# A change to a kernel

A Trainium2 kernel in raw Bass. Each change is traced through the code before it is run; then its result is given, and at the end why.

## The inputs

From the reference program:

~~~python
kernel_name = 'mk_decoder_postln_d1_seqx_r4_5c9d6a'
~~~

The reference program's inputs, by name, type and shape:

~~~text
x: float32 [16, 256, 256]
ctx_1024: float32 [16, 77, 256]
L0_attn_W_qkv: float32 [256, 768]
L0_attn_W_out: float32 [256, 256]
L0_xattn_Wq: float32 [256, 256]
L0_xattn_bq: float32 [256]
L0_xattn_Wk: float32 [256, 256]
L0_xattn_bk: float32 [256]
L0_xattn_Wv: float32 [256, 256]
L0_xattn_bv: float32 [256]
L0_xattn_Wo: float32 [256, 256]
L0_xattn_bo: float32 [256]
L0_ffn_router_w: float32 [256, 14]
L0_ffn_w1: float32 [14, 256, 512]
L0_ffn_b1: float32 [14, 512]
L0_ffn_w2: float32 [14, 512, 256]
L0_ffn_b2: float32 [14, 256]
~~~

## The kernel

This version passes the check below. Parts that the changes do not touch are left out, as marked.

~~~python
from contextlib import ExitStack
import concourse.bass as bass
import numpy as np
from concourse import mybir
P = 128
F32 = mybir.dt.float32
U32 = mybir.dt.uint32
I32 = mybir.dt.int32
ALU = mybir.AluOpType
ACT = mybir.ActivationFunctionType
AX = mybir.AxisListType.X
EPS = 1e-5
class Signal:
    def __init__(self, sem, per, unit=1):
        self.sem, self.per, self.unit = sem, per, unit
    def at(self, b, k=None):
        k = self.per - 1 if k is None else k
        return (b * self.per + (k + 1)) * self.unit
def wait(eng, sig, b, k=None):
    if isinstance(b, int) and b < 0:
        return
    eng.wait_ge(sig.sem, sig.at(b, k))
def decoder_layer(nc, x, ctx_in, w_qkv, w_out, wq, bq, wk, bk, wv, bv, wo, bo, router_w, w1, b1, w2, b2, out):
    B, S, D = x.shape
    K2 = ctx_in.shape[1]
    E, _, F = w1.shape
    H = 16
    DH = D // H
    SEG = 128
    NSEG = S // SEG
    KEYS = SEG // 2
    KC = D // P
    FC = F // P
    HH = H // KC
    NT = B * S // P
    TPB = S // P
    NTILE = NT + E - 1
    SCALE = float(DH) ** -0.5
    CH = -(-HH * K2 // P)
    LASTROWS = HH * K2 - (CH - 1) * P
    G0 = [min(c * P // (2 * K2), HH // 2 - 2) for c in range(CH)]
    assert (KC, NSEG, TPB, HH, DH, SEG // 2 * HH) == (2, 2, 2, 8, 16, 512) and 4 * K2 <= 512
    for g in range(HH // 2):
        lo, hi = 2 * g * K2 // P, (2 * (g + 1) * K2 - 1) // P
        assert hi == lo + 1 and all(0 <= g - G0[c] <= 1 for c in (lo, hi))
    with ExitStack() as top:
        def alloc(stack, name, shape, dt=F32):
            return stack.enter_context(nc.sbuf_tensor(name, shape, dt))
        def psum(name, shape):
            return top.enter_context(nc.psum_tensor(name, shape, F32))
        def signal(name, per, unit=1):
            return Signal(top.enter_context(nc.semaphore(name)), per, unit)
        ps_s = psum("ps_s", [P, 2, 512])
        ps_t = psum("ps_t", [P, 2, 512])
        ps_m = psum("ps_m", [P, 2, 512])
        ps_or = psum("ps_or", [P, 2, 512])
        ps_o, ps_r = ps_or[:, 0, :], ps_or[:, 1, :]
        w1s = alloc(top, "w1s", [P, E, KC, F])
        w2s = alloc(top, "w2s", [P, E, FC, D])
        logits = alloc(top, "logits", [P, NT, E])
        ident = alloc(top, "ident", [P, P])
        ones = alloc(top, "ones", [P, P])
        b1t = alloc(top, "b1t", [P, E * FC])
        eps = alloc(top, "eps", [P, 1])
        neg_half = alloc(top, "neg_half", [P, 1])
        with ExitStack() as part1:
            def sb1(name, shape, dt=F32):
                return alloc(part1, name, shape, dt)
            wqkv_s = sb1("wqkv_s", [P, KC, 3 * D])
            wout_s = sb1("wout_s", [P, KC, D])
            wT = sb1("wT", [P, 4, KC, D])
            router_s = sb1("router_s", [P, KC, E])
            bq_s = sb1("bq_s", [P, KC])
            bk_s = sb1("bk_s", [P, KC])
            bv_s = sb1("bv_s", [P, KC])
            bo_s = sb1("bo_s", [P, D])
            kmask = sb1("kmask", [P, HH])
            vmask = sb1("vmask", [P, CH, 64])
            xs = sb1("xs", [P, TPB, D])
            xres = sb1("xres", [P, TPB, D])
            xT = sb1("xT", [P, KC, S])
            xkT = sb1("xkT", [P, KC, NSEG, 2, KEYS])
            qT = sb1("qT", [P, KC, S])
            kT = sb1("kT", [P, KC, NSEG, KEYS])
            kblk = sb1("kblk", [P, KC, NSEG, HH, KEYS])
            vA = sb1("vA", [P, NSEG, D])
            prob = sb1("prob", [P, 2, 1024])
            probT = sb1("probT", [P, 2, 1024])
            mx = sb1("mx", [P, 2, H])
            den = sb1("den", [P, 2, H])
            rden = sb1("rden", [P, 2, H])
            rden_s = sb1("rden_s", [P, 2, H, DH])
            r_s = sb1("r_s", [P, 2 * P])
# ... lines 94 to 104 left out
            x1r = sb1("x1r", [P, TPB, D])
            x1T = sb1("x1T", [P, KC, S])
            qxT = sb1("qxT", [P, KC, S])
            ctx_s = sb1("ctx_s", [P, D])
# ... lines 109 to 112 left out
            x2s = sb1("x2s", [P, TPB, D])
            x2T = sb1("x2T", [P, KC, S])
        w_raw = [prob, probT]
        NG = NT * E
        XR = 4
        with ExitStack() as part2:
            def sb2(name, shape, dt=F32):
                return alloc(part2, name, shape, dt)
# ... lines 121 to 166 left out
        x2_dram = nc.dram_tensor("x2_rows", (B * S, D), F32, kind="Internal").ap()
# ... lines 168 to 179 left out
        UN = {"a": 2, "x": 4}
# ... lines 181 to 193 left out
        JN = {"xT": 2, "q": 2, "k": 1, "v": 2, "oa": 2, "x1T": 2, "ctxT": 1, "kx": 1, "qx": 2, "vx": 3, "ox": 2,
              "x2T": 2, "rt": 2}
        computed = {j: signal(f"computed_{j}", n) for j, n in JN.items()}
        taken = {j: signal(f"taken_{j}", n) for j, n in JN.items()}
# ... lines 198 to 208 left out
            part1_signals += group.values()
        pool2 = signal("pool2", 1)
        dve2 = signal("dve2", 1)
        exp2_done = signal("exp2_done", 1)
        counts_done = signal("counts_done", 1)
        hot_done = signal("hot_done", 1)
        entry_done = signal("entry_done", 1)
        hot_used = signal("hot_used", 1)
        table_done = signal("table_done", 1)
        table_ready = signal("table_ready", 1)
        f_names = ("idx_g_made", "idx_s_made", "xgT_done", "xgT_copied", "h_done", "h_copied", "hT_done", "gelu_done", "y_done",
                   "bias_added", "res_done", "st3_done", "mv3_done", "ve3_done", "rs3_done", "ln3_done")
        f = {n: signal(n, 1) for n in f_names}
        gathered = [signal(f"gathered{m}", 1, 16) for m in range(XR)]
        b2_loaded = [signal(f"b2_loaded{m}", 1, 16) for m in range(XR)]
        stored = [signal(f"stored{m}", 1, 16) for m in range(XR)]
        def wait_ring(eng, ring, g, m, behind=0):
            wait(eng, ring[(m - behind) % XR], g + (m - behind) // XR)
        def exists(b):
            return not isinstance(b, int) or 0 <= b < B
        JOBS = [
            [("ctxT", 0, 2), ("ox", 0, 3), ("kx", 0, 2), ("x1T", 1, 2)],
            [("qx", 0, 2), ("qx", 1, 2)],
            [("ox", 1, 3), ("vx", 0, 2), ("vx", 1, 2), ("vx", 2, 2)],
            [("oa", 0, 1), ("x2T", 0, 3), ("xT", 0, 0), ("xT", 1, 0), ("rt", 0, 3)],
            [("oa", 1, 1), ("q", 0, 0), ("q", 1, 0), ("k", 0, 0)],
            [("x2T", 1, 3), ("v", 0, 0), ("v", 1, 0), ("x1T", 0, 1), ("rt", 1, 3)],
        ]
        FLAT = [j for step in JOBS for j in step]
        assert len(FLAT) % 2 == 0
        UNITS = [("a", 0), ("a", 1), ("x", 0), ("x", 1), ("x", 2), ("x", 3)]
        LAG = {"a": 1, "x": 2}
        LAST_LAG = 3
        FIRST_FULL = LAST_LAG + 1
        def job_before(n, i):
            for back in range(2, 4 * len(FLAT), 2):
                m, it = (n - back) % len(FLAT), i + (n - back) // len(FLAT)
                if exists(it - FLAT[m][2]):
                    return FLAT[m][0], FLAT[m][1], it - FLAT[m][2]
            return None
        def unit_at(n, i):
            it = i + n // 6
            kind, k = UNITS[n % 6]
            return kind, k, it - LAG[kind], (n % 6) % 2
        def unit_before(n, i, by):
            for back in range(by, 24, by):
                u = unit_at(n - back, i)
                if exists(u[2]):
                    return u[:3]
            return None
        def wait_for(eng, signals, event):
            if event is not None:
                wait(eng, signals[event[0]], event[2], event[1])
        def bank_of(n):
            return ps_m[:, n % 2, 0:256]
        def jobs_of(step, i):
            start = sum(len(s) for s in JOBS[:step])
            for n, (job, k, lag) in enumerate(JOBS[step], start):
                if exists(i - lag):
                    yield n, job, k, i - lag
        block = top.enter_context(nc.Block())
        DVE_LEXP, DVE_ONEHOT, POOL2 = 3, 7, 4
        out_rows = out.rearrange("b s d -> (b s) d")
        def tail_of_part1(eng):
            for sig in part1_signals:
                wait(eng, sig, B - 1)
        N_LOADS = 12
        def for_tiles(eng, one, extra):
            first, last = 2 * XR, (NTILE - 2) // XR * XR
            for j in range(first):
                one(j, j // XR, j % XR)
            with eng.Fori(first // XR, last // XR) as g:
                for m in range(XR):
                    one(g * XR + m, g, m)
            for j in range(last, NTILE + extra):
                one(j, j // XR, j % XR)
        def loop_batches(eng, iteration):
            for i in range(FIRST_FULL):
                iteration(eng, i)
            with eng.Fori(FIRST_FULL, B) as i:
                iteration(eng, i)
            for i in range(B, B + LAST_LAG):
                iteration(eng, i)
        def settled(eng):
            eng.sem_inc(carried.sem, 1)
        def sp_iteration(sp, i):
            p, a, c, z = i, i - 1, i - 2, i - 3
            if exists(a):
                wait(sp, taken["oa"], a - 1, 1)
                sp.dma_start(xres[:], x_tiles(a)).then_inc(xres_loaded.sem, 16)
                wait(sp, computed["ctxT"], a - 1)
                sp.dma_start(ctx_s[0:K2, :], row_of(ctx_in, a)).then_inc(ctx_loaded.sem, 16)
            if exists(z):
                wait(sp, ln_done[2], z, 0)
                sp.dma_start(x2_tile(z, 0), x2s[:, 0, :]).then_inc(x2_stored[0].sem, 16)
                wait(sp, ln_done[2], z, 1)
                sp.dma_start(x2_tile(z, 1), x2s[:, 1, :]).then_inc(x2_stored[1].sem, 16)
            if not isinstance(i, int) or i < B - 1:
                wait(sp, computed["xT"], p)
                sp.dma_start(xs[:], x_tiles(p + 1)).then_inc(x_loaded.sem, 16)
        def row_of(t, b):
            if isinstance(b, int):
                return t[b]
            return t[bass.ds(b, 1)].rearrange("a s d -> (a s) d")
        def x_tiles(b):
            return row_of(x, b).rearrange("(t p) d -> p t d", p=P)
        def x2_tile(b, t):
            v = x2_dram.rearrange("(b t p) d -> b t p d", t=TPB, p=P)
            if isinstance(b, int):
                return v[b, t]
            return v[bass.ds(b, 1), t].rearrange("a p d -> (a p) d")
        def load_experts(sp, e):
            if isinstance(e, int):
                d1, d2, s1, s2 = w1s[:, e], w2s[:, e], w1[e], w2[e]
            else:
                d1 = w1s[:, bass.ds(e, 1)].rearrange("p a c f -> p (a c) f")
                d2 = w2s[:, bass.ds(e, 1)].rearrange("p a c f -> p (a c) f")
                s1 = w1[bass.ds(e, 1)].rearrange("a d f -> (a d) f")
                s2 = w2[bass.ds(e, 1)].rearrange("a d f -> (a d) f")
            sp.dma_start(d1, s1.rearrange("(c p) f -> p c f", p=P)).then_inc(experts_loaded.sem, 16)
            sp.dma_start(d2, s2.rearrange("(c p) d -> p c d", p=P)).then_inc(experts_loaded.sem, 16)
        @block.sync
        def _(sp):
            def load(dst, src):
                sp.dma_start(dst, src).then_inc(w_loaded.sem, 16)
            sp.dma_start(xs[:], x_tiles(0)).then_inc(x_loaded.sem, 16)
            load(wqkv_s[:], w_qkv.rearrange("(c p) n -> p c n", p=P))
            for n, w in enumerate((wq, wk, wv, wo)):
                raw = w_raw[n // 2][:, n % 2, 0:KC * D].rearrange("p (c d) -> p c d", c=KC)
                load(raw, w.rearrange("(c p) d -> p c d", p=P))
            load(wout_s[:], w_out.rearrange("(c p) n -> p c n", p=P))
            load(router_s[:], router_w.rearrange("(c p) n -> p c n", p=P))
            for dst, src in ((bq_s, bq), (bk_s, bk), (bv_s, bv)):
                with nc.allow_non_contiguous_dma("a bias of 256 values, by partition"):
                    load(dst[:], src.rearrange("(c p) -> p c", p=P))
            load(bo_s[:], bo.rearrange("(a d) -> a d", a=1).to_broadcast([P, D]))
            load(oTa[0:E * FC, 0, 0:P], b1.rearrange("e (c p) -> (e c) p", p=P))
            early = E - (B - 1 - FIRST_FULL)
            for i in range(FIRST_FULL):
                sp_iteration(sp, i)
                if i < early:
                    load_experts(sp, i)
            with sp.Fori(FIRST_FULL, B - 1) as i:
                sp_iteration(sp, i)
                load_experts(sp, i - (FIRST_FULL - early))
            for i in range(B - 1, B + LAST_LAG):
                sp_iteration(sp, i)
            sp.wait_ge(table_ready.sem, 2)
            def b2_load(j, g, m):
                e = sp.value_load(e_i[0:1, j:j + 1] if isinstance(j, int) else e_i[0:1, bass.ds(j, 1)],
                                  min_val=0, max_val=E - 1)
                wait(sp, f["bias_added"], j - XR)
                src = b2[bass.ds(e, 1), :].to_broadcast([P, D])
                sp.dma_start(b2r[:, m, :], src).then_inc(b2_loaded[m].sem, 16)
            for_tiles(sp, b2_load, 0)
        def transpose(dst, src):
            return nc.tensor.transpose(dst, src, ident[:])
        def pe_scores(pe, n, i):
            kind, k, b, par = unit_at(n, i)
            if not exists(b):
                return
            wait_for(pe, sub_done, unit_before(n, i, 1))
            if kind == "a":
                wait(pe, taken["q"], b)
                wait(pe, kblk_made, b)
                for h in range(KC):
                    last = nc.tensor.matmul(ps_s[:, h, :], qT[:, h, k * SEG:(k + 1) * SEG],
                                            kblk[:, h, k].rearrange("p h k -> p (h k)"), start=True, stop=True)
            else:
                wait(pe, taken["qx"], b)
                wait(pe, kxblk_made, b)
                t, h = k // 2, k % 2
                for q in range(2):
                    last = nc.tensor.matmul(ps_s[:, q, 0:4 * K2], qxT[:, h, t * P:(t + 1) * P],
                                            kxblk[:, h, 4 * q:4 * q + 4].rearrange("p h k -> p (h k)"),
                                            start=True, stop=True)
            last.then_inc(sc_done[kind].sem, 1)
        def pe_probT(pe, n, i):
            kind, k, b, par = unit_at(n, i)
            if not exists(b):
                return
            wait(pe, exp_done[kind], b, k)
            wait_for(pe, pT_copied, unit_before(n, i, 1))
            width = H * KEYS if kind == "a" else HH * K2
            for c in range(-(-width // P)):
                cols = min(P, width - c * P)
                last = transpose(ps_t[0:cols, c // 4, (c % 4) * P:(c % 4) * P + P],
                                 prob[:, par, c * P:c * P + cols])
            last.then_inc(pT_done[kind].sem, 1)
        def pe_attend(pe, n, i):
            kind, k, b, par = unit_at(n, i)
            if not exists(b):
                return
            wait_for(pe, norm_done, unit_before(n, i, 1))
            wait(pe, spread_done[kind], b, k)
            for h in range(KC if kind == "a" else 1):
                last = transpose(ps_r[:, h * P:(h + 1) * P],
                                 rden_s[:, par, h * HH:(h + 1) * HH].rearrange("p h d -> p (h d)"))
            last.then_inc(r_done[kind].sem, 1)
            wait(pe, pT_copied[kind], b, k)
            if kind == "a":
                wait(pe, taken["v"], b)
                for pair in range(H // 2):
                    g, h = pair % 4, pair // 4
                    last = nc.tensor.matmul(ps_o[32 * g:32 * g + 32, h * P:(h + 1) * P],
                                            vA[:, k, 32 * pair:32 * pair + 32],
                                            probT[:, par, pair * P:(pair + 1) * P], start=True, stop=True)
            else:
                wait(pe, taken["vx"], b)
                h = k % 2
                for part in range(2):
                    for g in range(HH // 2):
                        c = 2 * g * K2 // P + part
                        rows = LASTROWS if c == CH - 1 else P
                        off = 32 * (g - G0[c])
                        last = nc.tensor.matmul(ps_o[32 * g:32 * g + 32, 0:P], vX[0:rows, c, h, off:off + 32],
                                                probT[0:rows, par, c * P:(c + 1) * P],
                                                start=(part == 0), stop=(part == 1))
            last.then_inc(pv_done[kind].sem, 1)
        def pe_job(pe, n, job, k, b, i):
            dst = bank_of(n)
            wait_for(pe, taken, job_before(n, i))
            def project(lhs, rhs, dst=dst, width=D):
                for c in range(KC):
                    last = nc.tensor.matmul(dst[:, 0:width], lhs(c), rhs(c), start=(c == 0), stop=(c == KC - 1))
                return last
            cols = slice(k * P, (k + 1) * P)
            if job == "xT":
                wait(pe, x_loaded, b)
                for c in range(KC):
                    last = transpose(dst[:, c * P:(c + 1) * P], xs[:, k, c * P:(c + 1) * P])
            elif job == "x1T":
                wait(pe, ln_done[1], b, k)
                for c in range(KC):
                    last = transpose(dst[:, c * P:(c + 1) * P], x1[:, k, c * P:(c + 1) * P])
            elif job == "x2T":
                wait(pe, ln_done[2], b, k)
                for c in range(KC):
                    last = transpose(dst[:, c * P:(c + 1) * P], x2s[:, k, c * P:(c + 1) * P])
            elif job == "ctxT":
                wait(pe, ctx_loaded, b)
                for c in range(KC):
                    last = nc.tensor.transpose(dst[:, c * P:c * P + K2], ctx_s[0:K2, c * P:(c + 1) * P],
                                               ident[0:K2, 0:K2])
            elif job == "q":
                wait(pe, taken["xT"], b)
                last = project(lambda c: wqkv_s[:, c, cols], lambda c: xT[:, c, :])
            elif job == "k":
                for h in range(KC):
                    last = project(lambda c: wqkv_s[:, c, D + h * P:D + (h + 1) * P],
                                   lambda c: xkT[:, c, :, 0, :], dst[:, h * P:], P)
            elif job == "v":
                wait(pe, taken["xT"], b)
                last = project(lambda c: xkT[:, c, k].rearrange("p w k -> p (w k)"),
                               lambda c: wqkv_s[:, c, 2 * D:3 * D])
            elif job == "oa":
                wait(pe, norm_done["a"], b, k)
                last = project(lambda c: oTa[:, c, cols], lambda c: wout_s[:, c, :])
            elif job == "qx":
                wait(pe, taken["x1T"], b)
                last = project(lambda c: wT[:, 0, c, cols], lambda c: x1T[:, c, :])
            elif job == "kx":
                wait(pe, taken["ctxT"], b)
                for h in range(KC):
                    last = project(lambda c: wT[:, 1, c, h * P:(h + 1) * P],
                                   lambda c: ctxT3[:, c].rearrange("p r k -> p (r k)")[:, 0:P], dst[:, h * P:], P)
            elif job == "vx":
                wait(pe, taken["ctxT"], b)
                for m, ch in enumerate(range(2 * k, min(2 * k + 2, CH))):
                    off = ch * P % K2
                    last = project(
                        lambda c: ctxT3[:, c].rearrange("p r k -> p (r k)")[:, off:off + P],
                        lambda c: wT[:, 2, c].rearrange("p (h j) -> p h j", h=KC)[:, :, 32 * G0[ch]:32 * G0[ch] + 64],
                        dst[:, m * P:], P)
            elif job == "ox":
                wait(pe, norm_done["x"], b, 2 * k + 1)
                last = project(lambda c: oTx[:, c, cols], lambda c: wT[:, 3, c, :])
            elif job == "rt":
                wait(pe, taken["x2T"], b, k)
                last = project(lambda c: x2T[:, c, cols], lambda c: router_s[:, c, :], dst, E)
            last.then_inc(computed[job].sem, 1)
        def pe_iteration(pe, i):
            for s in range(6):
                pe_scores(pe, s, i)
                pe_probT(pe, s - 1, i)
                pe_attend(pe, s - 2, i)
                for n, job, k, b in jobs_of(s, i):
                    pe_job(pe, n, job, k, b, i)
        @block.tensor
        def _(pe):
            pe.wait_ge(w_loaded.sem, 16 * N_LOADS)
            pe.wait_ge(consts_ready.sem, 1)
            for n in range(4):
                raw = w_raw[n // 2][:, n % 2, 0:KC * D].rearrange("p (c d) -> p c d", c=KC)
                ps = (ps_s, ps_t)[n // 2][:, n % 2, :]
                for c in range(KC):
                    for r in range(KC):
                        last = transpose(ps[:, c * D + r * P:c * D + (r + 1) * P], raw[:, r, c * P:(c + 1) * P])
            nc.tensor.transpose(ps_o[:, 0:E * FC], oTa[0:E * FC, 0, 0:P],
                                ident[0:E * FC, 0:E * FC]).then_inc(wT_ready.sem, 1)
            pe.wait_ge(wT_drained.sem, 1)
            for c in range(KC):
                last = nc.tensor.matmul(ps_m[:, 0, 0:D], bv_s[:, c:c + 1].to_broadcast([P, P]), wT[:, 3, c, :],
                                        start=(c == 0), stop=(c == KC - 1))
            last.then_inc(wT_ready.sem, 1)
            pe.wait_ge(bo_ready.sem, 1)
            loop_batches(pe, pe_iteration)
            pe.wait_ge(pool2.sem, POOL2)
            pe.wait_ge(dve2.sem, DVE_ONEHOT)
            hot = onehot[:].rearrange("p t e -> p (t e)")
            nc.tensor.matmul(ps_s[:, 0, 0:NG], tri[:], hot, start=True, stop=True)
            nc.tensor.matmul(ps_s[:, 1, 0:NG], ones[:], hot, start=True, stop=True).then_inc(counts_done.sem, 1)
            pe.wait_ge(entry_done.sem, 1)
            for t in range(NT):
# ... lines 523 to 528 left out
            def gathered_rows(j, g, m):
                wait_ring(pe, gathered, g, m)
                wait(pe, f["xgT_copied"], j - 2)
                for c in range(KC):
                    last = transpose(ps_or[:, m % 2, c * P:(c + 1) * P], xg[:, m, c * P:(c + 1) * P])
                last.then_inc(f["xgT_done"].sem, 1)
            def expert_of(j):
                return pe.value_load(e_i[0:1, j:j + 1] if isinstance(j, int) else e_i[0:1, bass.ds(j, 1)],
                                     min_val=0, max_val=E - 1)
            def one(j, g, m):
                if not isinstance(j, int) or 1 <= j <= NTILE:
                    wait(pe, f["h_copied"], j - 1)
                    wait(pe, f["gelu_done"], j - 3)
# ... lines 542 to 544 left out
                    last.then_inc(f["hT_done"].sem, 1)
                if not isinstance(j, int) or j < NTILE:
                    e = expert_of(j)
                    wait(pe, f["xgT_copied"], j)
# ... lines 549 to 553 left out
                    last.then_inc(f["h_done"].sem, 1)
                if not isinstance(j, int) or j + 1 < NTILE:
                    gathered_rows(j + 1, g + (m + 1) // XR, (m + 1) % XR)
                if not isinstance(j, int) or 1 <= j <= NTILE:
# ... lines 558 to 566 left out
            for_tiles(pe, one, 1)
        def act_probT(act, n, i):
            kind, k, b, par = unit_at(n, i)
            if not exists(b):
                return
            wait(act, pT_done[kind], b, k)
            wait_for(act, pv_done, unit_before(n, i, 2))
            if kind == "a":
                last = nc.scalar.copy(probT[:, par, :], ps_t[:].rearrange("p b n -> p (b n)"))
            else:
                nc.scalar.copy(probT[:, par, 0:512], ps_t[:, 0, :])
                last = nc.scalar.copy(probT[0:LASTROWS, par, 512:640], ps_t[0:LASTROWS, 1, 0:P])
            last.then_inc(pT_copied[kind].sem, 1)
        def act_spread(act, n, i):
            kind, k, b, par = unit_at(n, i)
            if not exists(b):
                return
            heads = H if kind == "a" else HH
            wait(act, rec_done[kind], b, k)
            wait_for(act, r_done, unit_before(n, i, 2))
            nc.scalar.copy(rden_s[:, par, 0:heads],
                           rden[:, par, 0:heads, None].to_broadcast([P, heads, DH])).then_inc(
                               spread_done[kind].sem, 1)
        def act_rden(act, n, i):
            kind, k, b, par = unit_at(n, i)
            if not exists(b):
                return
            wait(act, r_done[kind], b, k)
            wait_for(act, norm_done, unit_before(n, i, 1))
            width = KC * P if kind == "a" else P
            nc.scalar.copy(r_s[:, 0:width], ps_r[:, 0:width]).then_inc(r_copied[kind].sem, 1)
        def act_exp(act, n, i):
            kind, k, b, par = unit_at(n, i)
            if not exists(b):
                return
            width = H * KEYS if kind == "a" else HH * K2
            wait(act, sub_done[kind], b, k)
            nc.scalar.activation(prob[:, par, 0:width], prob[:, par, 0:width], ACT.Exp,
                                 scale=SCALE).then_inc(exp_done[kind].sem, 1)
        def act_take(act, n, job, k, b):
            src = bank_of(n)
            wait(act, computed[job], b, k)
            pair = src.rearrange("p (c n) -> p c n", c=KC)
            cols = slice(k * P, (k + 1) * P)
            if job == "xT":
                wait(act, computed["q"], b - 1)
                wait(act, computed["v"], b - 1)
                nc.scalar.copy(xT[:, :, cols], pair)
                grid = pair.rearrange("p c (r o k e) -> p c r o k e", o=2, k=8, e=2)
                dst = xkT[:, :, k].rearrange("p c w (r o k) -> p c w r o k", o=2, k=8)
                for o in range(2):
                    for c in range(KC):
                        keys = grid[:, c, None, :, o, :, o].to_broadcast([P, 2, SEG // 32, 8])
                        last = nc.scalar.copy(dst[:, c, :, :, o, :], keys)
            elif job == "q":
                wait(act, sc_done["a"], b - 1)
                last = nc.scalar.copy(qT[:, k, :], src)
            elif job == "k":
                wait(act, kblk_made, b - 1)
                last = nc.scalar.copy(kT[:].rearrange("p c s k -> p (c s k)"), src)
            elif job == "v":
                wait(act, pv_done["a"], b - 1)
                dst = vA[:, k, :].rearrange("p (g o d) -> p g o d", o=2, d=DH)
                s4 = src.rearrange("p (g o d) -> p g o d", o=2, d=DH)
                for o in range(2):
                    rows = slice(o * KEYS, (o + 1) * KEYS)
                    last = nc.scalar.copy(dst[rows, :, o, :], s4[rows, :, o, :])
            elif job == "x1T":
                wait(act, computed["qx"], b - 1)
                last = nc.scalar.copy(x1T[:, :, cols], pair)
            elif job == "ctxT":
                wait(act, computed["kx"], b - 1)
                wait(act, computed["vx"], b - 1)
                for c in range(KC):
                    last = nc.scalar.copy(ctxT3[:, c], pair[:, c, None, 0:K2].to_broadcast([P, 3, K2]))
            elif job == "kx":
                wait(act, kxblk_made, b - 1)
                for c in range(KC):
                    last = nc.scalar.activation(kxT[:, c, :], pair[:, c, 0:K2], ACT.Identity, bias=bk_s[:, c:c + 1])
            elif job == "qx":
                wait(act, sc_done["x"], b - 1)
                last = nc.scalar.activation(qxT[:, k, :], src, ACT.Identity, bias=bq_s[:, k:k + 1])
            elif job == "x2T":
                wait(act, computed["rt"], b - 1, k)
                last = nc.scalar.copy(x2T[:, :, cols], pair)
            elif job == "rt":
                t = b * TPB + k
                dst = logits[:, t, :] if isinstance(t, int) else logits[:, bass.ds(t, 1), :].rearrange("p a e -> p (a e)")
                last = nc.scalar.copy(dst, src[:, 0:E])
            last.then_inc(taken[job].sem, 1)
        BY_DVE = ("oa", "ox", "vx")
        def act_iteration(act, i):
            for s in range(6):
                act_probT(act, s - 1, i)
                act_rden(act, s - 2, i)
                act_spread(act, s - 1, i)
                mine = [j for j in jobs_of(s, i) if j[1] not in BY_DVE]
                for j in mine[:1]:
                    act_take(act, *j)
                act_exp(act, s, i)
                for j in mine[1:]:
                    act_take(act, *j)
        @block.scalar
        def _(act):
            act.wait_ge(wT_ready.sem, 1)
            for n in range(4):
                ps = (ps_s, ps_t)[n // 2][:, n % 2, :]
                nc.scalar.copy(wT[:, n].rearrange("p c d -> p (c d)"), ps)
            nc.scalar.copy(b1t[:], ps_o[:, 0:E * FC]).then_inc(wT_drained.sem, 1)
            act.wait_ge(consts_ready.sem, 1)
            loop_batches(act, act_iteration)
            act.wait_ge(dve2.sem, DVE_LEXP)
            nc.scalar.activation(lexp[:].rearrange("p t e -> p (t e)"), tmp_a[:].rearrange("p t e -> p (t e)"),
                                 ACT.Exp).then_inc(exp2_done.sem, 1)
            act.wait_ge(table_ready.sem, 2)
            def rows_copy(j, m):
                wait(act, f["xgT_done"], j)
                wait(act, f["h_done"], j - 2)
                nc.scalar.copy(xgT[:, m % 2, :], ps_or[:, m % 2, 0:D]).then_inc(f["xgT_copied"].sem, 1)
            def one(j, g, m):
                if not isinstance(j, int) or 1 <= j <= NTILE:
                    e = act.value_load(e_i[0:1, j - 1:j] if isinstance(j, int) else e_i[0:1, bass.ds(j - 1, 1)],
                                       min_val=0, max_val=E - 1)
                    wait(act, f["hT_done"], j - 1)
                    wait(act, f["y_done"], j - 3)
                    for c in range(FC):
                        last = nc.scalar.activation(hT[:, (m - 1) % 2, c, :],
                                                    ps_t[:, (m - 1) % 2, c * P:(c + 1) * P], ACT.Gelu,
                                                    bias=b1t[:, bass.ds(e * FC + c, 1)])
                    last.then_inc(f["gelu_done"].sem, 1)
                if not isinstance(j, int) or j + 1 < NTILE:
                    rows_copy(j + 1, m + 1)
            rows_copy(0, 0)
            for_tiles(act, one, 1)
        def unit_views(kind, par):
            if kind == "a":
                return (ps_s[:].rearrange("p b (h k) -> p (b h) k", k=KEYS),
                        prob[:, par, :].rearrange("p (h k) -> p h k", k=KEYS), H, mx[:, par, :],
                        mx[:, par, :, None].to_broadcast([P, H, KEYS]))
            return (ps_s[:, :, 0:4 * K2].rearrange("p b (h k) -> p b h k", k=K2),
                    prob[:, par, 0:HH * K2].rearrange("p (b h k) -> p b h k", b=2, k=K2), HH,
                    mx[:, par, 0:HH].rearrange("p (b h) -> p b h", b=2),
                    mx[:, par, 0:HH].rearrange("p (b h) -> p b h", b=2)[:, :, :, None].to_broadcast([P, 2, 4, K2]))
        def dve_softmax(dve, n, i):
            kind, k, b, par = unit_at(n, i)
            if not exists(b):
                return
            s, p, _, m, mb = unit_views(kind, par)
            wait(dve, sc_done[kind], b, k)
            nc.vector.tensor_reduce(m, s, axis=AX, op=ALU.max).then_inc(max_done[kind].sem, 1)
            wait(dve, max_done[kind], b, k)
            wait_for(dve, pT_done, unit_before(n, i, 2))
            nc.vector.tensor_tensor(p, s, mb, ALU.subtract).then_inc(sub_done[kind].sem, 1)
        def dve_denominator(dve, n, i):
            kind, k, b, par = unit_at(n, i)
            if not exists(b):
                return
            heads, width = (H, KEYS) if kind == "a" else (HH, K2)
            wait(dve, exp_done[kind], b, k)
            nc.vector.tensor_reduce(den[:, par, 0:heads],
                                    prob[:, par, 0:heads * width].rearrange("p (h k) -> p h k", k=width),
                                    axis=AX, op=ALU.add).then_inc(sum_done[kind].sem, 1)
            wait(dve, sum_done[kind], b, k)
            wait_for(dve, spread_done, unit_before(n, i, 2))
            nc.vector.reciprocal(rden[:, par, 0:heads], den[:, par, 0:heads]).then_inc(rec_done[kind].sem, 1)
        def dve_normalise(dve, n, i):
            kind, k, b, par = unit_at(n, i)
            if not exists(b):
                return
            wait(dve, pv_done[kind], b, k)
            wait(dve, r_copied[kind], b, k)
            if kind == "a":
                wait(dve, computed["oa"], b - 1, k)
                last = nc.vector.tensor_tensor(oTa[:, :, k * SEG:(k + 1) * SEG],
                                               ps_o[:, 0:256].rearrange("p (c n) -> p c n", c=KC),
                                               r_s[:].rearrange("p (c n) -> p c n", c=KC), ALU.mult)
            else:
                t, h = k // 2, k % 2
                wait(dve, computed["ox"], b - 1, t)
                last = nc.vector.tensor_tensor(oTx[:, h, t * P:(t + 1) * P], ps_o[:, 0:P], r_s[:, 0:P], ALU.mult)
            last.then_inc(norm_done[kind].sem, 1)
        def dve_take(dve, n, job, k, b):
            src = bank_of(n)
            wait(dve, computed[job], b, k)
            if job == "vx":
                wait(dve, pv_done["x"], b - 1)
                chunks = slice(2 * k, min(2 * k + 2, CH))
                m = chunks.stop - chunks.start
                nc.vector.tensor_tensor(vX[:, chunks], src[:, 0:m * P].rearrange("p (c h j) -> p c h j", c=m, h=KC),
                                        vmask[:, chunks, None, :].to_broadcast([P, m, KC, 64]),
                                        ALU.mult).then_inc(taken[job].sem, 1)
                return
            which = 1 if job == "oa" else 2
            s = sums(which, k)
            q = 2 * (which - 1) + k
            if job == "oa":
                wait(dve, xres_loaded, b)
                add = xres[:, k, :]
            else:
                wait(dve, x1r_made, b)
                add = x1r[:, k, :]
            nc.vector.tensor_tensor(s[:], src, add, ALU.add).then_inc(taken[job].sem, 1)
            wait(dve, taken[job], b, k)
            nc.vector.bn_stats(st[:, q, :], s[:]).then_inc(stats_done[which].sem, 1)
            wait(dve, stats_done[which], b, k)
            wait(dve, eps_added[which], b - 1, k)
            settled(dve)
            nc.vector.bn_aggr(mv[:, q, :], st[:, q, :]).then_inc(mean_done[which].sem, 1)
        def sums(which, k):
            return ((sum1, sum1b), (sum2, sum2b))[which - 1][k]
        def dve_layernorm(dve, which, k, b):
            if not exists(b):
                return
            q = 2 * (which - 1) + k
            wait(dve, rstd_done[which], b, k)
            if which == 1:
                wait(dve, computed["x1T"], b - 1, 1)
                wait(dve, x1r_made, b - 1)
                dst = x1
            else:
                wait(dve, computed["x2T"], b - 1, k)
                wait(dve, x2_stored[k], b - 1)
                dst = x2s
            nc.vector.tensor_scalar(dst[:, k, :], sums(which, k)[:], mv[:, q, 0:1], rstd[:, q:q + 1],
                                    ALU.subtract, ALU.mult).then_inc(ln_done[which].sem, 1)
        def dve_iteration(dve, i):
            for s in range(6):
                dve_denominator(dve, s - 1, i)
                dve_softmax(dve, s, i)
                if s in (4, 5):
                    dve_layernorm(dve, 1, s - 4, i - 1)
                if s in (1, 3):
                    dve_layernorm(dve, 2, s // 2, i - 3)
                dve_normalise(dve, s - 2, i)
                for n, job, k, b in jobs_of(s, i):
                    if job in BY_DVE:
                        dve_take(dve, n, job, k, b)
        @block.vector
        def _(dve):
            nc.vector.memset(vA[:].rearrange("p s d -> p (s d)"), 0.0)
            nc.vector.memset(eps[:], EPS)
            nc.vector.memset(neg_half[:], -0.5).then_inc(dve2.sem, 1)
            dve.wait_ge(wT_ready.sem, 2)
            dve.wait_ge(w_loaded.sem, 16 * N_LOADS)
            nc.vector.tensor_tensor(bo_s[:], ps_m[:, 0, 0:D], bo_s[:], ALU.add).then_inc(bo_ready.sem, 1)
            dve.wait_ge(consts_ready.sem, 1)
            loop_batches(dve, dve_iteration)
            chain = [1]
            def link(ins):
                chain[0] += 1
                ins.then_inc(dve2.sem, 1)
                dve.wait_ge(dve2.sem, chain[0])
                return chain[0]
            flat = lambda t: t[:].rearrange("p a b -> p (a b)")
            tail_of_part1(dve)
            dve.wait_ge(pool2.sem, POOL2)
            link(nc.vector.tensor_reduce(lmax[:], logits[:], axis=AX, op=ALU.max))
            n = link(nc.vector.tensor_tensor(tmp_a[:], logits[:], lmax[:, :, None].to_broadcast([P, NT, E]),
                                             ALU.subtract))
            assert n == DVE_LEXP
            link(nc.vector.tensor_tensor(onehot[:], logits[:], lmax[:, :, None].to_broadcast([P, NT, E]),
                                         ALU.is_equal))
# ... lines 829 to 909 left out
            for_tiles(dve, one, 3)
        def pool_rstd(pool, which, k, b):
            if not exists(b):
                return
            q = 2 * (which - 1) + k
            wait(pool, mean_done[which], b, k)
            wait(pool, ln_done[which], b - 1, k)
            nc.gpsimd.tensor_tensor(ve[:, q:q + 1], mv[:, q, 1:2], eps[:], ALU.add).then_inc(eps_added[which].sem, 1)
            wait(pool, eps_added[which], b, k)
            nc.gpsimd.tensor_tensor(rstd[:, q:q + 1], ve[:, q:q + 1], neg_half[:], ALU.pow).then_inc(
                rstd_done[which].sem, 1)
        def pool_iteration(pool, i):
            p, a, c, z = i, i - 1, i - 2, i - 3
            pool_rstd(pool, 2, 0, z)
            if exists(c):
                wait(pool, taken["kx"], c)
                wait(pool, sc_done["x"], c - 1)
                for h in range(KC):
# ... lines 928 to 931 left out
            if exists(c):
                wait(pool, ln_done[1], c)
                wait(pool, taken["ox"], c - 1)
                nc.gpsimd.tensor_tensor(x1r[:], x1[:], bo_s[:, None, :].to_broadcast([P, TPB, D]),
                                        ALU.add).then_inc(x1r_made.sem, 1)
# ... lines 937 to 949 left out
            def link(ins):
                made[0] += 1
                ins.then_inc(consts_made.sem, 1)
                pool.wait_ge(consts_made.sem, made[0])
# ... lines 954 to 992 left out
            def column(c, j):
                return table[:, c, j:j + 1] if isinstance(j, int) else table[:, c, bass.ds(j, 1)]
            def gather(j, g, m):
                wait(pool, f["res_done"], j - XR)
                wait(pool, f["xgT_done"], j - XR)
                wait_ring(pool, gathered, g, m, XR)
                nc.gpsimd.tensor_copy(idx_g[:, m:m + 1], column(0, j)).then_inc(f["idx_g_made"].sem, 1)
                wait(pool, f["idx_g_made"], j)
                settled(pool)
                nc.gpsimd.indirect_dma_start(xg[:, m, :], None, x2_dram,
                                             bass.IndirectOffsetOnAxis(ap=idx_g[:, m:m + 1], axis=0),
                                             bounds_check=B * S - 1, oob_is_err=False).then_inc(gathered[m].sem, 16)
# ... lines 1005 to 1030 left out
_INS = ["x", "ctx_1024", "L0_attn_W_qkv", "L0_attn_W_out", "L0_xattn_Wq", "L0_xattn_bq", "L0_xattn_Wk",
        "L0_xattn_bk", "L0_xattn_Wv", "L0_xattn_bv", "L0_xattn_Wo", "L0_xattn_bo", "L0_ffn_router_w", "L0_ffn_w1",
        "L0_ffn_b1", "L0_ffn_w2", "L0_ffn_b2"]
def kernel(**inputs):
# ... lines 1035 to 1038 left out
    for name in _INS:
        a = np.ascontiguousarray(inputs[name])
        arrays[f"in_{name}"] = a
        args.append(nc.dram_tensor(f"in_{name}", a.shape, mybir.dt.from_np(a.dtype), kind="ExternalInput").ap())
    shape = inputs["x"].shape
    args.append(nc.dram_tensor("out", shape, mybir.dt.float32, kind="ExternalOutput").ap())
# ... lines 1045 to 1048 left out
~~~

## The check

Each version is built for the chip and then run in the instruction-level simulator with its race detector on. The run must end, and the outputs must be finite and agree with the reference within bounds. A version can fail by a data race, a semaphore race, a deadlock, NaN or inf, wrong values, a read of memory that it has not written, or a refusal by the build. The simulator fills memory that was never written with NaN and refuses most reads of bytes that still belong to an earlier tile.

## Change 1, to the kernel above

~~~diff
--- before.py
+++ after.py
@@ -69,7 +69,7 @@
             wqkv_s = sb1("wqkv_s", [P, KC, 3 * D])
             wout_s = sb1("wout_s", [P, KC, D])
             wT = sb1("wT", [P, 4, KC, D])
-            router_s = sb1("router_s", [P, KC, E])
+            router_s = sb1("router_s", [P, KC, 64])
             bq_s = sb1("bq_s", [P, KC])
             bk_s = sb1("bk_s", [P, KC])
             bv_s = sb1("bv_s", [P, KC])
@@ -227,13 +227,17 @@
         def exists(b):
             return not isinstance(b, int) or 0 <= b < B
         JOBS = [
-            [("ctxT", 0, 2), ("ox", 0, 3), ("kx", 0, 2), ("x1T", 1, 2)],
-            [("qx", 0, 2), ("qx", 1, 2)],
-            [("ox", 1, 3), ("vx", 0, 2), ("vx", 1, 2), ("vx", 2, 2)],
-            [("oa", 0, 1), ("x2T", 0, 3), ("xT", 0, 0), ("xT", 1, 0), ("rt", 0, 3)],
-            [("oa", 1, 1), ("q", 0, 0), ("q", 1, 0), ("k", 0, 0)],
-            [("x2T", 1, 3), ("v", 0, 0), ("v", 1, 0), ("x1T", 0, 1), ("rt", 1, 3)],
+            [("ctxT", 0, 2), ("ox", 0, 3), ("x1T", 1, 2), ("kx", 0, 2)],
+            [("qx", 0, 2), ("qx", 1, 2), ("x2T", 0, 3)],
+            [("vx", 0, 2), ("ox", 1, 3), ("vx", 1, 2), ("vx", 2, 2)],
+            [("xT", 0, 0), ("oa", 0, 1), ("xT", 1, 0), ("rt", 0, 3)],
+            [("q", 0, 0), ("oa", 1, 1), ("k", 0, 0), ("q", 1, 0)],
+            [("v", 0, 0), ("x2T", 1, 3), ("v", 1, 0), ("x1T", 0, 1), ("rt", 1, 3)],
         ]
+        PE_ORDER = ("scores", "job", "probT", "job", "attend")
+        ACT_ORDER = ("job", "probT", "spread", "rden", "job", "exp")
+        DVE_ORDER = ("softmax", "denominator", "layernorm", "normalise")
+        LN_STEPS = {4: (1, 0), 5: (1, 1), 1: (2, 0), 3: (2, 1)}
         FLAT = [j for step in JOBS for j in step]
         assert len(FLAT) % 2 == 0
         UNITS = [("a", 0), ("a", 1), ("x", 0), ("x", 1), ("x", 2), ("x", 3)]
@@ -337,7 +341,7 @@
                 raw = w_raw[n // 2][:, n % 2, 0:KC * D].rearrange("p (c d) -> p c d", c=KC)
                 load(raw, w.rearrange("(c p) d -> p c d", p=P))
             load(wout_s[:], w_out.rearrange("(c p) n -> p c n", p=P))
-            load(router_s[:], router_w.rearrange("(c p) n -> p c n", p=P))
+            load(router_s[:, :, 0:E], router_w.rearrange("(c p) n -> p c n", p=P))
             for dst, src in ((bq_s, bq), (bk_s, bk), (bv_s, bv)):
                 with nc.allow_non_contiguous_dma("a bias of 256 values, by partition"):
                     load(dst[:], src.rearrange("(c p) -> p c", p=P))
@@ -485,15 +489,22 @@
                 last = project(lambda c: oTx[:, c, cols], lambda c: wT[:, 3, c, :])
             elif job == "rt":
                 wait(pe, taken["x2T"], b, k)
-                last = project(lambda c: x2T[:, c, cols], lambda c: router_s[:, c, :], dst, E)
+                last = project(lambda c: x2T[:, c, cols], lambda c: router_s[:, c, :], dst, 64)
             last.then_inc(computed[job].sem, 1)
         def pe_iteration(pe, i):
             for s in range(6):
-                pe_scores(pe, s, i)
-                pe_probT(pe, s - 1, i)
-                pe_attend(pe, s - 2, i)
-                for n, job, k, b in jobs_of(s, i):
-                    pe_job(pe, n, job, k, b, i)
+                jobs = list(jobs_of(s, i))
+                for what in PE_ORDER:
+                    if what == "scores":
+                        pe_scores(pe, s, i)
+                    elif what == "probT":
+                        pe_probT(pe, s - 1, i)
+                    elif what == "attend":
+                        pe_attend(pe, s - 2, i)
+                    elif what == "job" and jobs:
+                        pe_job(pe, *jobs.pop(0), i)
+                for job in jobs:
+                    pe_job(pe, *job, i)
         @block.tensor
         def _(pe):
             pe.wait_ge(w_loaded.sem, 16 * N_LOADS)
@@ -657,15 +668,20 @@
         BY_DVE = ("oa", "ox", "vx")
         def act_iteration(act, i):
             for s in range(6):
-                act_probT(act, s - 1, i)
-                act_rden(act, s - 2, i)
-                act_spread(act, s - 1, i)
                 mine = [j for j in jobs_of(s, i) if j[1] not in BY_DVE]
-                for j in mine[:1]:
-                    act_take(act, *j)
-                act_exp(act, s, i)
-                for j in mine[1:]:
-                    act_take(act, *j)
+                for what in ACT_ORDER:
+                    if what == "probT":
+                        act_probT(act, s - 1, i)
+                    elif what == "rden":
+                        act_rden(act, s - 2, i)
+                    elif what == "spread":
+                        act_spread(act, s - 1, i)
+                    elif what == "exp":
+                        act_exp(act, s, i)
+                    elif what == "job" and mine:
+                        act_take(act, *mine.pop(0))
+                for job in mine:
+                    act_take(act, *job)
         @block.scalar
         def _(act):
             act.wait_ge(wT_ready.sem, 1)
@@ -791,19 +807,25 @@
                                     ALU.subtract, ALU.mult).then_inc(ln_done[which].sem, 1)
         def dve_iteration(dve, i):
             for s in range(6):
-                dve_denominator(dve, s - 1, i)
-                dve_softmax(dve, s, i)
-                if s in (4, 5):
-                    dve_layernorm(dve, 1, s - 4, i - 1)
-                if s in (1, 3):
-                    dve_layernorm(dve, 2, s // 2, i - 3)
-                dve_normalise(dve, s - 2, i)
-                for n, job, k, b in jobs_of(s, i):
-                    if job in BY_DVE:
-                        dve_take(dve, n, job, k, b)
+                mine = [j for j in jobs_of(s, i) if j[1] in BY_DVE]
+                for what in DVE_ORDER:
+                    if what == "denominator":
+                        dve_denominator(dve, s - 1, i)
+                    elif what == "softmax":
+                        dve_softmax(dve, s, i)
+                    elif what == "layernorm" and s in LN_STEPS:
+                        which, k = LN_STEPS[s]
+                        dve_layernorm(dve, which, k, i - (1 if which == 1 else 3))
+                    elif what == "normalise":
+                        dve_normalise(dve, s - 2, i)
+                    elif what == "job" and mine:
+                        dve_take(dve, *mine.pop(0))
+                for job in mine:
+                    dve_take(dve, *job)
         @block.vector
         def _(dve):
             nc.vector.memset(vA[:].rearrange("p s d -> p (s d)"), 0.0)
+            nc.vector.memset(router_s[:, :, E:], 0.0)
             nc.vector.memset(eps[:], EPS)
             nc.vector.memset(neg_half[:], -0.5).then_inc(dve2.sem, 1)
             dve.wait_ge(wT_ready.sem, 2)
~~~

### Trace

1. Hunks in order.
 - `router_s` widens from E to 64 floats per chunk.
 - `JOBS` is reordered, so the `ps_m` bank (n % 2) of some jobs changes. `x2T` 0 moves from step 3 to step 1. Four new tables give orders.
 - The router DMA writes columns 0:E only.
 - The `rt` matmul streams 64 columns.
 - PE interleaves jobs with scores, probT and attend.
 - ACT puts its first job first and spread before rden.
 - DVE puts softmax before denominator; layer norm is driven by `LN_STEPS`.
 - DVE gains a memset of `router_s[:, :, E:]`.

2. Job positions. New FLAT: 0 ctxT, 1 ox0, 2 x1T1, 3 kx, 4 qx0, 5 qx1, 6 x2T0, 7 vx0, 8 ox1, 9 vx1, 10 vx2, 11 xT0, 12 oa0, 13 xT1, 14 rt0, 15 q0, 16 oa1, 17 k, 18 q1, 19 v0, 20 x2T1, 21 v1, 22 x1T0, 23 rt1. That is 24, even, as before. Each signal needs k ascending within a batch: x1T 0 (lag 1, step 5) precedes x1T 1 (lag 2, step 0 of the next trip); ox, oa, x2T, rt, q, v and vx also ascend. The counts match `JN`.

3. Can a `ps_m` bank be overwritten early? `wait_for(pe, taken, job_before(n, i))` is computed from FLAT, so it follows the new order. At i=0, xT0 (bank 1) has no predecessor, xT1 waits for xT0, q0 for xT1. q1 (18, bank 0) has none, but PE has waited for `bo_ready`, which follows the DVE read of bank 0. In the tail, absent jobs are skipped by `exists`. From i=4 every job exists, and back-references reach trip 3, whose lag-3 batch is 0.

4. Router padding: who writes columns E:64 before PE reads them? The DVE memset does, and the DVE later issues the add carrying `bo_ready`, for which PE waits before `loop_batches`. The Trainium skill's TensorE page gives VectorE a strict FIFO queue, but its VectorE page warns that a same-engine read after write is unsafe without a wait. Here DVE waits for `wT_ready` 2 and `w_loaded` between the memset and the add, and the reader is PE, much later, after many more DVE completions: rt needs x2T, hence `ln_done[2]`. The DMA covers columns 0:E only, disjoint bytes. The output fills columns 0:64 of a 256-column area, one bank, and ACT reads `src[:, 0:E]`. Zero times finite `x2T` makes no NaN. The load count stays 12. Growth is under 512 bytes per partition; the total cannot be formed.

5. Does DVE's swap break `prob`, `mx` or `den`? Softmax(s) overwrites `prob` of unit s-2. DVE read that unit in denominator(s-2) at step s-1, then waited for `sum_done`; PE's read is covered by the `pT_done` wait. `mx` of that parity was read by subtract(s-2), and denominator(s-2) waited for `exp_done`, which follows `sub_done`. `den` at denominator(s-1) was last read by reciprocal(s-3), and normalise(s-3) at step s-1 waited for `r_copied`, downstream of `rec_done`. `rden` has its `spread_done` wait. All three hold.

6. ACT's swap. `probT` waits for `pv_done` two units back, `rden_s` for `r_done`, `r_s` for `norm_done`. These waits are explicit. Spread(s-1) now precedes rden(s-2): does it form a circle? It needs denominator(s-1), which needs softmax(s), which needs scores(s), the first PE item of the step, and pT_done(s-2) from step s-1. None needs rden(s-2).

7. Deadlock, a full trip.
 - Step 0: PE does ctxT, probT(x3), ox0, attend(x2), x1T1, kx. ox0 needs norm x1, made at the previous step 5. ACT takes ctxT, then rden(x2) after attend, x1T1, exp. kx waits for ox0's take, which DVE reaches after normalise(x2), fed by that rden. `x1r` was made in the previous trip.
 - Step 1: qx1 waits for kx taken, at ACT's step 0 end. x2T0 is last on PE; layer norm (2,0) sits after denominator(0) on DVE and needs Pool's first item, fed by ox0.
 - Step 2: vx1 waits for vx0 taken, after normalise(0); that needs attend(0), ahead of vx1 on PE, and ACT rden(0). vx2 waits for ox1's take, which needs no later PE work.
 - Step 3: xT1 follows attend(1); ACT takes it after rden(1). rt0 waits for oa0 taken, after normalise(1), whose attend precedes rt0. x2T0 was taken in step 1.
 - Step 4: q0 needs both xT takes, done. k waits for q0 taken; q1 waits for oa1 taken, which needs layer norm (1,0) and normalise(2), both fed earlier.
 - Step 5: v0, x2T1 (needs q1 taken), attend(3), v1, x1T0, rt1 (v1 and x2T1 taken) run down without a circle.

8. Pool's lines are partly left out. Could the key-block build block rstd(1,0)? Before the change q1 and then k waited behind oa1's take, itself behind layer norm (1,0), so the passing Pool order must already put rstd(1,0) before the wait on k. The new order asks for nothing earlier.

9. Write-after-read on operands of moved jobs.
 - `xT`/`xkT`: takes wait for q and v of b-1; k precedes v on PE, and matmuls complete in order by the skill's TensorE page. k itself has no xT wait, but q0 at 15 precedes it with one.
 - `qT`, `vA`, `vX`, `kT`, `qxT`, `x2T` keep their waits. x2T0 waits for rt0 of b-1, at step 3 of the prior trip.
 - `sum2` is rewritten by ox0 after layer norm (2,0) of the previous trip: that fed PE x2T0 at step 1, whose end precedes scores(2), which DVE waited for.
 - SP needs `ln_done[2]` z and `computed["xT"]`, neither depending on SP's later lines; xres for oa was issued first.

10. Prologue: at i=0 step 3 only xT0 and xT1 exist; PE and ACT both pop them in order. At i=1 oa0 stands between them and waits for norm(0), made at step 2. At B, lag-0 jobs vanish, removing waits only.

11. Weighing. No printed line opens a race or circle. The riskiest new access is PE's read of the padded `router_s` columns, closed by `pe.wait_ge(bo_ready.sem, 1)` behind the DVE memset. The riskiest order is q1 behind oa1's take, closed by rden(2) standing ahead of it on ACT. What remains is unseen Pool lines and space. The forecast is a pass.

Verdict before the run: it passes the check (chance of passing: 88 in 100).

### Result

The version deadlocked.

~~~text
DeadlockException: Deadlock detected!
simulate(): machine quiescent with 5 timeline(s) still parked — deadlock:
  Core 0: PE waits for DVE, DVE waits for PE.
  The program has branches, so an instruction said to be still to come may never run.
  Core 0: PE is stuck at I-691 (EventSemaphore, just before kernel.py:437): taken_vx (Sem161) is 0 and must be >= 1. DVE I-4822 (TensorTensor, kernel.py:771) would add 1, but comes 2 instructions after I-4819, where DVE is stuck; 14 more instructions would add to it.
  Core 0: DVE is stuck at I-4819 (EventSemaphore, just before kernel.py:756): pv_done_a (Sem121) is 2 and must be >= 3. PE I-709 (Matmult, kernel.py:417) would add 1, but comes 16 instructions after I-691, where PE is stuck; 7 more instructions would add to it.
  Core 0: SP is stuck at I-80 (DMACopy, kernel.py:312): computed_xT (Sem139) is 4 and must be >= 6. PE I-722 (Matmult, kernel.py:369) would add 1, but comes 25 instructions after I-691, where PE is stuck; 5 more instructions would add to it.
  Core 0: ACT is stuck at I-3365 (EventSemaphore, just before kernel.py:608): r_done_a (Sem119) is 2 and must be >= 3. PE I-699 (Matmult, kernel.py:369) would add 1, but comes 7 instructions after I-691, where PE is stuck; 7 more instructions would add to it.
  Core 0: PL is stuck at I-6104 (EventSemaphore, just before kernel.py:939): mean_done1 (Sem170) is 2 and must be >= 3. DVE I-4849 (BNStatsAggregate, kernel.py:790) would add 1, but comes 17 instructions after I-4819, where DVE is stuck; 7 more instructions would add to it.
~~~

## Trying a fix

PE waits before a matmul for `taken_vx` 1; DVE's stop at `pv_done_a` 3 means unit a 0 of batch 1, so i=2. There `ox` 1 would have batch -1, and `jobs_of` drops it. The change's `jobs.pop(0)` then puts `vx` 1 into the second "job" slot, ahead of attend(0). `vx` 1 waits for `vx` 0's take, which DVE reaches only after normalise(0), which waits for attend(0): a circle. With all jobs present `vx` 1 follows attend(0). At i=B both `xT` jobs vanish, so `rt` 0 slips ahead of attend(1) on PE and ahead of rden(1) on ACT, the same slip. Absent jobs must keep their slots. Yielding them from `jobs_of` and returning early in the three job functions serves every list and keeps all orders.

~~~diff
--- before.py
+++ after.py
@@ -269,6 +269,5 @@
             start = sum(len(s) for s in JOBS[:step])
             for n, (job, k, lag) in enumerate(JOBS[step], start):
-                if exists(i - lag):
-                    yield n, job, k, i - lag
+                yield n, job, k, i - lag
         block = top.enter_context(nc.Block())
         DVE_LEXP, DVE_ONEHOT, POOL2 = 3, 7, 4
@@ -431,4 +430,6 @@
             last.then_inc(pv_done[kind].sem, 1)
         def pe_job(pe, n, job, k, b, i):
+            if not exists(b):
+                return
             dst = bank_of(n)
             wait_for(pe, taken, job_before(n, i))
@@ -616,4 +617,6 @@
                                  scale=SCALE).then_inc(exp_done[kind].sem, 1)
         def act_take(act, n, job, k, b):
+            if not exists(b):
+                return
             src = bank_of(n)
             wait(act, computed[job], b, k)
@@ -763,4 +766,6 @@
             last.then_inc(norm_done[kind].sem, 1)
         def dve_take(dve, n, job, k, b):
+            if not exists(b):
+                return
             src = bank_of(n)
             wait(dve, computed[job], b, k)
~~~

Absent jobs now use up their slots without instructions, so the first and last trips are subsets of the full trip's order, in which the printed waits form no circle. `job_before` already skips absent jobs, and counts, tiles and full-trip code stay as they were. The risks left are Pool's unseen lines, another user of `jobs_of` in left-out lines, and a race in the full trips or the 64-column router matmul that the deadlock hid. These look small, so a pass is likely. Chance of passing: 86 in 100.

The patched version passed the check.

The run confirms that holding slots for absent jobs removes the circle, with no wait added and the change's four order tables kept (the patched version was not run on a chip). It cures the fault and gives up nothing of the change. The slip at i=B never showed in a message, and the guards in `act_take` and `pe_job` were not tested apart. The one in `dve_take` is needed only because `jobs_of` now yields absent jobs, since `DVE_ORDER` has no "job" slot.

## Why change 1 failed

The deciding rule comes from the code: each of two in-order queues waits on an increment that stands behind the other queue's wait. In the passing kernel `pe_attend` stood before every job of the step, so an absent job could not pull a later one ahead of it. A chip would hang too; the Trainium skill's page on debugging hangs names unsatisfiable waits as a usual cause.

The trace in hindsight. The forecast was wrong. Step 7 traced "a full trip" and closed step 2 with "that needs attend(0), ahead of vx1 on PE". That holds only while ox1 exists. Step 10 covered the partial trips but tried only step 3 at i=0 and i=1, never i=2, where lag-2 jobs exist and lag-3 jobs do not. The printed lag of ox1, `jobs.pop(0)` and the filter in `jobs_of` were enough to find it, so step 11's "No printed line opens a race or circle" is false.

Step 10 also said "At B, lag-0 jobs vanish, removing waits only". This is false, because the remaining jobs move forward. At i=B, step 3 leaves oa0 and rt0 on PE. PE issues rt0 before attend(1), and rt0 waits for oa0's take, which stands behind normalise(1) on DVE. That is a second circle, which no run reached; the patched version removes it by keeping the slots of xT0 and xT1. Step 3's account of `job_before` was right about banks but says nothing of places in the queue.

To carry over. When jobs are dealt into fixed slots of an engine's order after absent ones are filtered out, write out each engine's queue for every partial trip at both ends, one per distinct lag above 0, and check each wait there, since missing jobs pull later ones ahead of the work they depend on.
